# Issue of the embedding-row gathers on the GpSimd queue and the semaphore waits around it

A Trainium2 kernel in raw Bass, reviewed for correctness before it was run.

## The reference

~~~python
import numpy as np
import jax
import jax.numpy as jnp
def _softmax(x, axis=-1):
    return jax.nn.softmax(x, axis=axis)
def _gelu(x):
    return jax.nn.gelu(x, approximate=True)
def _silu(x):
    return jax.nn.silu(x)
def _sigmoid(x):
    return jax.nn.sigmoid(x)
def _layernorm(x, axis=-1, eps=1e-05):
    m = jnp.mean(x, axis=axis, keepdims=True)
    v = jnp.var(x, axis=axis, keepdims=True)
    return (x - m) / jnp.sqrt(v + eps)
def _scatter_add(tgt, idx, src, axis=0):
    return tgt.at[idx].add(src)
def _segment_sum(src, seg, n):
    return jax.ops.segment_sum(src, seg, n)
kernel_name = 'mk_rec_standalone_d1_rec_r8_900268'
def setup_inputs(seed: int=0):
    np.random.seed(seed)
    _w = jnp.asarray
    def _rec_inputs():
        import jax
        import jax.numpy as jnp
        _rk = jax.random.key(seed)
        r_price = 0.00386106 + 1.00199 * jax.random.normal(jax.random.fold_in(_rk, 1), (2048,), jnp.float32)
        r_x_cat = jnp.stack([jax.random.randint(jax.random.fold_in(jax.random.fold_in(_rk, 2), 0), (2048,), 17, 99964, jnp.int32), jax.random.randint(jax.random.fold_in(jax.random.fold_in(_rk, 2), 1), (2048,), 3, 99987, jnp.int32), jax.random.randint(jax.random.fold_in(jax.random.fold_in(_rk, 2), 2), (2048,), 1, 99978, jnp.int32), jax.random.randint(jax.random.fold_in(jax.random.fold_in(_rk, 2), 3), (2048,), 11, 99990, jnp.int32), jax.random.randint(jax.random.fold_in(jax.random.fold_in(_rk, 2), 4), (2048,), 10, 99996, jnp.int32), jax.random.randint(jax.random.fold_in(jax.random.fold_in(_rk, 2), 5), (2048,), 7, 99998, jnp.int32), jax.random.randint(jax.random.fold_in(jax.random.fold_in(_rk, 2), 6), (2048,), 5, 99990, jnp.int32), jax.random.randint(jax.random.fold_in(jax.random.fold_in(_rk, 2), 7), (2048,), 4, 99996, jnp.int32), jax.random.randint(jax.random.fold_in(jax.random.fold_in(_rk, 2), 8), (2048,), 6, 99995, jnp.int32), jax.random.randint(jax.random.fold_in(jax.random.fold_in(_rk, 2), 9), (2048,), 2, 99998, jnp.int32), jax.random.randint(jax.random.fold_in(jax.random.fold_in(_rk, 2), 10), (2048,), 0, 99993, jnp.int32), jax.random.randint(jax.random.fold_in(jax.random.fold_in(_rk, 2), 11), (2048,), 1, 12500, jnp.int32), jax.random.randint(jax.random.fold_in(jax.random.fold_in(_rk, 2), 12), (2048,), 18, 12500, jnp.int32), jax.random.randint(jax.random.fold_in(jax.random.fold_in(_rk, 2), 13), (2048,), 1, 99995, jnp.int32), jax.random.randint(jax.random.fold_in(jax.random.fold_in(_rk, 2), 14), (2048,), 0, 99998, jnp.int32), jax.random.randint(jax.random.fold_in(jax.random.fold_in(_rk, 2), 15), (2048,), 4, 99999, jnp.int32), jax.random.randint(jax.random.fold_in(jax.random.fold_in(_rk, 2), 16), (2048,), 6, 12498, jnp.int32), jax.random.randint(jax.random.fold_in(jax.random.fold_in(_rk, 2), 17), (2048,), 0, 99997, jnp.int32), jax.random.randint(jax.random.fold_in(jax.random.fold_in(_rk, 2), 18), (2048,), 16, 99994, jnp.int32), jax.random.randint(jax.random.fold_in(jax.random.fold_in(_rk, 2), 19), (2048,), 9, 99997, jnp.int32), jax.random.randint(jax.random.fold_in(jax.random.fold_in(_rk, 2), 20), (2048,), 0, 99981, jnp.int32), jax.random.randint(jax.random.fold_in(jax.random.fold_in(_rk, 2), 21), (2048,), 8, 99999, jnp.int32), jax.random.randint(jax.random.fold_in(jax.random.fold_in(_rk, 2), 22), (2048,), 0, 99988, jnp.int32), jax.random.randint(jax.random.fold_in(jax.random.fold_in(_rk, 2), 23), (2048,), 0, 99993, jnp.int32), jax.random.randint(jax.random.fold_in(jax.random.fold_in(_rk, 2), 24), (2048,), 2, 12499, jnp.int32), jax.random.randint(jax.random.fold_in(jax.random.fold_in(_rk, 2), 25), (2048,), 5, 99988, jnp.int32)], axis=0)
        return (r_price, r_x_cat)
    r_price, r_x_cat = _rec_inputs()
    def _L0_rec_setup():
        import jax, jax.numpy as jnp
        import numpy as np
        NUM_FIELDS = 26
        VOCAB = 12500
        B = 2048
        D = 64
        BM1, BM2 = (128, 64)
        TM1, TM2 = (256, 1)
        NUM_FEATS = NUM_FIELDS + 1
        NUM_INTER = NUM_FEATS * (NUM_FEATS - 1) // 2
        TOP_IN = NUM_INTER + BM2
        _IU, _JU = np.triu_indices(NUM_FEATS, k=1)
        key = jax.random.key(seed)
        ks = jax.random.split(key, 13)
        x_cat = jax.random.randint(ks[0], (NUM_FIELDS, B), 0, VOCAB)
        price = jax.random.normal(ks[1], (B,), dtype=jnp.float32)
        emb_tables = jax.random.normal(ks[2], (NUM_FIELDS, VOCAB, D), dtype=jnp.float32) * 0.05
        Wp = jax.random.normal(ks[3], (1, D), dtype=jnp.float32) * 0.1
        bp = jnp.zeros((D,), jnp.float32)
        W1 = jax.random.normal(ks[4], (D, BM1), dtype=jnp.float32) * 0.1
        b1 = jnp.zeros((BM1,), jnp.float32)
        W2 = jax.random.normal(ks[5], (BM1, BM2), dtype=jnp.float32) * 0.1
        b2 = jnp.zeros((BM2,), jnp.float32)
        Wt1 = jax.random.normal(ks[6], (TOP_IN, TM1), dtype=jnp.float32) * 0.05
        bt1 = jnp.zeros((TM1,), jnp.float32)
        Wt2 = jax.random.normal(ks[7], (TM1, TM2), dtype=jnp.float32) * 0.05
        bt2 = jnp.zeros((TM2,), jnp.float32)
        return {'x_cat': x_cat, 'price': price, 'emb_tables': emb_tables, 'Wp': Wp, 'bp': bp, 'W1': W1, 'b1': b1, 'W2': W2, 'b2': b2, 'Wt1': Wt1, 'bt1': bt1, 'Wt2': Wt2, 'bt2': bt2}
    _L0_rec_all = _L0_rec_setup()
    _L0_rec_in = {k: v for k, v in _L0_rec_all.items() if k in ('emb_tables', 'Wp', 'bp', 'W1', 'b1', 'W2', 'b2', 'Wt1', 'bt1', 'Wt2', 'bt2')}
    del _L0_rec_all
    return {'r_price': r_price, 'r_x_cat': r_x_cat, 'L0_rec_emb_tables': _L0_rec_in['emb_tables'], 'L0_rec_Wp': _L0_rec_in['Wp'], 'L0_rec_bp': _L0_rec_in['bp'], 'L0_rec_W1': _L0_rec_in['W1'], 'L0_rec_b1': _L0_rec_in['b1'], 'L0_rec_W2': _L0_rec_in['W2'], 'L0_rec_b2': _L0_rec_in['b2'], 'L0_rec_Wt1': _L0_rec_in['Wt1'], 'L0_rec_bt1': _L0_rec_in['bt1'], 'L0_rec_Wt2': _L0_rec_in['Wt2'], 'L0_rec_bt2': _L0_rec_in['bt2']}
def reference(r_price, r_x_cat, L0_rec_emb_tables, L0_rec_Wp, L0_rec_bp, L0_rec_W1, L0_rec_b1, L0_rec_W2, L0_rec_b2, L0_rec_Wt1, L0_rec_bt1, L0_rec_Wt2, L0_rec_bt2):
    import jax
    import jax.numpy as jnp
    def _L0_rec_ref(x_cat, price, emb_tables, Wp, bp, W1, b1, W2, b2, Wt1, bt1, Wt2, bt2):
        import jax, jax.numpy as jnp
        import numpy as np
        NUM_FIELDS = 26
        VOCAB = 12500
        B = 2048
        D = 64
        BM1, BM2 = (128, 64)
        TM1, TM2 = (256, 1)
        NUM_FEATS = NUM_FIELDS + 1
        NUM_INTER = NUM_FEATS * (NUM_FEATS - 1) // 2
        TOP_IN = NUM_INTER + BM2
        _IU, _JU = np.triu_indices(NUM_FEATS, k=1)
        emb = emb_tables[jnp.arange(NUM_FIELDS)[:, None], x_cat]
        emb = jnp.transpose(emb, (1, 0, 2))
        dense_embed = price[:, None] @ Wp + bp
        feats = jnp.concatenate([emb, dense_embed[:, None, :]], axis=1)
        gram = jnp.einsum('bid,bjd->bij', feats, feats)
        interactions = gram[:, _IU, _JU]
        h = jax.nn.relu(dense_embed @ W1 + b1)
        dense_out = jax.nn.relu(h @ W2 + b2)
        concat = jnp.concatenate([interactions, dense_out], axis=1)
        t = jax.nn.relu(concat @ Wt1 + bt1)
        out = (t @ Wt2 + bt2)[:, 0]
        return out
    y = _L0_rec_ref(r_x_cat, r_price, L0_rec_emb_tables, L0_rec_Wp, L0_rec_bp, L0_rec_W1, L0_rec_b1, L0_rec_W2, L0_rec_b2, L0_rec_Wt1, L0_rec_bt1, L0_rec_Wt2, L0_rec_bt2)
    return y
_drawn_inputs = setup_inputs
def setup_inputs(seed=0):
    import zlib
    import numpy as np
    out = dict(_drawn_inputs(seed))
    spreads = {'L0_rec_bp': (0.0, 0.1),
     'L0_rec_b1': (0.0, 0.1),
     'L0_rec_b2': (0.0, 0.1),
     'L0_rec_bt1': (0.0, 0.1)}
    factors = {}
    for name, (base, spread) in spreads.items():
        noise = np.random.default_rng([zlib.crc32(name.encode()), seed]).standard_normal(out[name].shape)
        drawn = base * np.exp(spread * noise) if base else spread * noise
        out[name] = jnp.asarray(drawn.astype(out[name].dtype))
    for name, factor in factors.items():
        out[name] = (out[name] * factor).astype(out[name].dtype)
    return out
~~~

## The kernel before

This version passed the check below.

~~~python
from contextlib import ExitStack
import concourse.bass as bass
from concourse import mybir
FIELDS, VOCAB, BATCH, D = 26, 12500, 2048, 64
BM1, BM2, TM1 = 128, 64, 256
P = 128
TILES = BATCH // P
SLOTS = FIELDS + 1
PAD = 32
QUAD = 32
GROUP = P // QUAD
HALF = P // 2
UNITS = 2
UNIT = HALF // UNITS
GROUPS = HALF // GROUP
ROUNDS = 4
RG = GROUPS // ROUNDS
SLABS = -(-SLOTS // GROUP)
BANK = 512
CHUNKS = [(0, 8), (8, 16), (16, 24), (24, 26)]
WARM = {TILES - 2: (0, 12, 4, 1, 1), TILES - 1: (0, 7, 3, 1, 1)}
TO_GRAM, TO_TOP = 4, 5
NPAIR = SLOTS * (SLOTS - 1) // 2
ROW = FIELDS * D
WP, BP, B1, B2, BT1, WT2, BT2 = 0, 1, 2, 3, 4, 6, 8
CONSTS = 9
def rec_kernel(nc, price, x_cat, table, consts, w1, w2, wt1_pairs, wt1_dense, out):
    fp32, i32, u32 = mybir.dt.float32, mybir.dt.int32, mybir.dt.uint32
    ALU, ACT = mybir.AluOpType, mybir.ActivationFunctionType
    with ExitStack() as ctx:
        def sb(name, shape, dt=fp32):
            return ctx.enter_context(nc.sbuf_tensor(name, shape, dt))
        def pb(name, shape):
            return ctx.enter_context(nc.psum_tensor(name, shape, fp32))
        def sem(name):
            return ctx.enter_context(nc.semaphore(name))
        raw_idx = sb("raw_idx", [P, TILES * FIELDS], i32)
        field_base = sb("field_base", [P, FIELDS], i32)
        last_base = sb("last_base", [P, FIELDS], i32)
        wrap = sb("wrap", [P, TILES * FIELDS])
        wrapped = sb("wrapped", [P, TILES * FIELDS])
        clamped = sb("clamped", [P, TILES * FIELDS])
        row_idx = sb("row_idx", [P, TILES * FIELDS], u32)
        gathered = sb("gathered", [P, TILES * ROW])
        feats = sb("feats", [P, HALF, PAD])
        gram = sb("gram", [P, SLABS * P])
        ident = sb("ident", [P, P])
        price_bc = sb("price_bc", [P, BATCH])
        dense = sb("dense", [D, P])
        hidden = sb("hidden", [BM1, P])
        dense_out = sb("dense_out", [BM2, P])
        top = sb("top", [P, 2 * P])
        scores = sb("scores", [1, BATCH])
        consts_sb = sb("consts_sb", [P, CONSTS])
        w1_sb, w2_sb = sb("w1_sb", [D, BM1]), sb("w2_sb", [BM1, BM2])
        wt1p_sb, wt1d_sb = sb("wt1p_sb", [P, SLABS * TM1]), sb("wt1d_sb", [BM2, TM1])
        def const(col, part=slice(0, P)):
            return consts_sb[part, col:col + 1]
        ps_gram = [pb(f"ps_gram{i}", [P, 2 * BANK]) for i in range(2)]
        ps_trans = [pb(f"ps_trans{i}", [P, BANK]) for i in range(2)]
        ps_mlp = [pb(f"ps_mlp{i}", [P, BANK]) for i in range(2)]
        ps_top = [ps_mlp[m][:, 0:P] for m in range(2)]
        ps_hidden = ps_mlp[0][:, P:2 * P]
        ps_dense_out = ps_mlp[0][0:BM2, 2 * P:3 * P]
        ps_score = ps_mlp[1][0:1, P:2 * P]
        first_idx_loaded = sem("first_idx_loaded")
        idx_loaded = sem("idx_loaded")
        base_made = sem("base_made")
        idx_step = sem("idx_step")
        rows_made = sem("rows_made")
        small_loaded = sem("small_loaded")
        price_loaded = sem("price_loaded")
        pairs_loaded = sem("pairs_loaded")
        ident_zeroed = sem("ident_zeroed")
        ident_made = sem("ident_made")
        feats_zeroed = sem("feats_zeroed")
        chunk_gathered = [sem(f"chunk_gathered{c}") for c in range(len(CHUNKS))]
        chunk_transposed = [sem(f"chunk_transposed{c}") for c in range(len(CHUNKS))]
        trans_evac_dve = sem("trans_evac_dve")
        trans_evac_act = sem("trans_evac_act")
        dense_made = sem("dense_made")
        dense_slot_set = sem("dense_slot_set")
        hidden_summed = sem("hidden_summed")
        hidden_made = sem("hidden_made")
        dense_out_summed = sem("dense_out_summed")
        dense_out_made = sem("dense_out_made")
        gram_done = sem("gram_done")
        gram_evac_dve = sem("gram_evac_dve")
        gram_evac_act = sem("gram_evac_act")
        top_summed = [sem(f"top_summed{m}") for m in range(2)]
        top_made = sem("top_made")
        score_summed = sem("score_summed")
        score_stored = sem("score_stored")
        out_written = sem("out_written")
        rows = table.rearrange("f v d -> (f v) d")
        NC = len(CHUNKS)
        gram_to = gram[:, :].rearrange("p (j h g s) -> p h g j s", j=SLABS, h=2, g=GROUPS, s=GROUP)
        gram_from = [ps[:, :].rearrange("p (h g s j c) -> p h g s j c", h=2, g=RG, s=GROUP, j=PAD // GROUP, c=GROUP)
                     for ps in ps_gram]
        def evacuate_gram(copy, r, quads):
            last = None
            for s in quads:
                for c in range(GROUP):
                    last = copy(gram_to[QUAD * c:QUAD * (c + 1), :, RG * r:RG * (r + 1), :, s],
                                gram_from[r % 2][QUAD * s:QUAD * (s + 1), :, :, s, 0:SLABS, c])
            return last
        def evacuate_chunk(copy, c, q):
            f0, f1 = CHUNKS[c]
            n = (f1 - f0) // 2
            src = ps_trans[c % 2][:, 0:n * P].rearrange("p (k h b) -> p h b k", k=n, h=2)
            for h in range(2):
                last = copy(feats[D * h:D * (h + 1), :, 1 + f0 + q:f1 + q:2], src[D * q:D * (q + 1), h, :, :])
            return last
        def evacuate_unit_chunk(copy, c, kk):
            f0, f1 = CHUNKS[c]
            src = ps_trans[c % 2][:, :].rearrange("p (m q h b) -> p m q h b", m=BANK // P, q=2, h=2)
            for u in range(UNITS):
                slots = [s for s in range(f0 + kk, f1, 2) if s // (FIELDS // 2) == u]
                if not slots:
                    continue
                m0, n, f = (slots[0] - f0) // 2, len(slots), 1 + 2 * (slots[0] % (FIELDS // 2))
                for h in range(2):
                    dst = feats[D * h:D * (h + 1), UNIT * u:UNIT * (u + 1), f:f + 4 * n]
                    dst = dst.rearrange("p b (m r) -> p m r b", r=4)[:, :, 0:2, :]
                    last = copy(dst, src[D * kk:D * (kk + 1), m0:m0 + n, :, h, :])
            return last
        block = ctx.enter_context(nc.Block())
        @block.sync
        def _(sp):
            sp.dma_start(raw_idx[:, 0:FIELDS], x_cat[:, 0:FIELDS]).then_inc(first_idx_loaded, 16)
            sp.dma_start(raw_idx[:, FIELDS:], x_cat[:, FIELDS:]).then_inc(idx_loaded, 16)
            sp.dma_start(price_bc[:, :], price.rearrange("(o b) -> o b", o=1).to_broadcast([P, BATCH])).then_inc(price_loaded, 16)
            sp.dma_start(wt1p_sb[:, :], wt1_pairs).then_inc(pairs_loaded, 16)
            sp.wait_ge(score_stored, TILES + 1)
            sp.dma_start(out.rearrange("(o b) -> o b", o=1), scores[:, :]).then_inc(out_written, 16)
            sp.wait_ge(out_written, 16)
        @block.gpsimd
        def _(pool):
            pool.iota(field_base[:, :], pattern=[[VOCAB, FIELDS]], base=0, channel_multiplier=0).then_inc(base_made, 1)
            for q in range(2):
                pool.wait_ge(base_made, q + 1)
                pool.iota(last_base[HALF * q:HALF * (q + 1), :], pattern=[[0, UNITS], [2 * VOCAB, FIELDS // 2]],
                          base=q * VOCAB, channel_multiplier=0).then_inc(base_made, 1)
            pool.wait_ge(base_made, 3)
            pool.memset(ident[:, :], 0.0).then_inc(ident_zeroed, 1)
            pool.wait_ge(ident_zeroed, 1)
            pool.affine_select(out=ident[:, :], in_=ident[:, :], compare_op=ALU.not_equal, fill=1.0,
                               base=0, pattern=[[-1, P]], channel_multiplier=1).then_inc(ident_made, 1)
            for t in range(TILES):
                if t == 0:
                    pool.wait_ge(rows_made, 1)
                else:
                    pool.wait_ge(rows_made, 3)
                for c, (f0, f1) in enumerate(CHUNKS):
                    if t > 0:
                        pool.wait_ge(chunk_gathered[c], 16 * (f1 - f0) * t)
                    for f in range(f0, f1):
                        at = t * FIELDS + f
                        pool.indirect_dma_start(out=gathered[:, at * D:(at + 1) * D], out_offset=None, in_=rows,
                                                in_offset=bass.IndirectOffsetOnAxis(ap=row_idx[:, at:at + 1], axis=0))\
                            .then_inc(chunk_gathered[c], 16)
        @block.scalar
        def _(act):
            act.dma_start(consts_sb[:, :], consts).then_inc(small_loaded, 16)
            act.dma_start(w1_sb[:, :], w1).then_inc(small_loaded, 16)
            act.dma_start(w2_sb[:, :], w2).then_inc(small_loaded, 16)
            act.dma_start(wt1d_sb[:, :], wt1_dense).then_inc(small_loaded, 16)
            act.wait_ge(small_loaded, 16 * 4)
            act.wait_ge(price_loaded, 16)
            act.wait_ge(feats_zeroed, 1)
            act.sem_inc(trans_evac_act, 2)
            act.sem_inc(gram_evac_act, 2)
            act.sem_inc(score_stored, 1)
            def dense_features(dst, part, first, n, t):
                return nc.scalar.activation(dst, price_bc[part, t * P + first:t * P + first + n], ACT.Identity,
                                            bias=const(BP, part), scale=const(WP, part))
            def odd_fields(c, t, evacuate=evacuate_chunk):
                act.wait_ge(chunk_transposed[c], t + 1)
                evacuate(nc.scalar.copy, c, 1).then_inc(trans_evac_act, 1)
            def gram_round(r, t):
                act.wait_ge(gram_done, ROUNDS * t + r + 1)
                evacuate_gram(nc.scalar.copy, r, (2, 3)).then_inc(gram_evac_act, 1)
            def dense_parts(t):
                dense_features(dense[:, :], slice(0, D), 0, P, t).then_inc(dense_made, 1)
                dense_features(feats[0:D, :, 0], slice(0, D), 0, HALF, t).then_inc(dense_slot_set, 1)
                dense_features(feats[D:P, :, 0], slice(D, P), HALF, HALF, t).then_inc(dense_slot_set, 1)
            def hidden_relu(t):
                act.wait_ge(hidden_summed, t + 1)
                nc.scalar.activation(hidden[:, :], ps_hidden, ACT.Relu, bias=const(B1)).then_inc(hidden_made, 1)
            def dense_out_relu(t):
                act.wait_ge(dense_out_summed, t + 1)
                nc.scalar.activation(dense_out[:, :], ps_dense_out, ACT.Relu, bias=const(B2, slice(0, BM2)))\
                    .then_inc(dense_out_made, 1)
            def top_relu(t):
                act.wait_ge(top_summed[0], t + 1)
                nc.scalar.activation(top[:, 0:P], ps_top[0], ACT.Relu, bias=const(BT1)).then_inc(top_made, 1)
            def store_scores(t):
                act.wait_ge(score_summed, t + 1)
                nc.scalar.activation(scores[:, t * P:(t + 1) * P], ps_score, ACT.Identity,
                                     bias=const(BT2, slice(0, 1))).then_inc(score_stored, 1)
            def tile(t, first=False, next_evacuate=evacuate_chunk):
                dense_parts(t)
                odd_fields(1, t)
                hidden_relu(t)
                odd_fields(2, t)
                dense_out_relu(t)
                odd_fields(3, t)
                if not first:
                    store_scores(t - 1)
                for r in range(ROUNDS):
                    gram_round(r, t)
                odd_fields(0, t + 1, evacuate=next_evacuate)
                top_relu(t)
            odd_fields(0, 0)
            tile(0, first=True)
            for t in range(1, TILES - 2):
                tile(t)
            tile(TILES - 2, next_evacuate=evacuate_unit_chunk)
            t = TILES - 1
            dense_parts(t)
            odd_fields(1, t, evacuate_unit_chunk)
            hidden_relu(t)
            dense_out_relu(t)
            store_scores(t - 1)
            for r in range(ROUNDS // 2):
                gram_round(r, t)
            odd_fields(2, t, evacuate_unit_chunk)
            odd_fields(3, t, evacuate_unit_chunk)
            for r in range(ROUNDS // 2, ROUNDS):
                gram_round(r, t)
            top_relu(t)
            store_scores(t)
        @block.vector
        def _(dve):
            steps = [0]
            def step(instruction):
                instruction.then_inc(idx_step, 1)
                steps[0] += 1
                dve.wait_ge(idx_step, steps[0])
            def clamp(a, b):
                step(nc.vector.tensor_scalar(wrap[:, a:b], raw_idx[:, a:b], 0.0, float(VOCAB), ALU.is_lt, ALU.mult))
                step(nc.vector.tensor_tensor(wrapped[:, a:b], wrap[:, a:b], raw_idx[:, a:b], ALU.add))
                step(nc.vector.tensor_scalar(clamped[:, a:b], wrapped[:, a:b], 0.0, float(VOCAB - 1), ALU.max, ALU.min))
            dve.wait_ge(first_idx_loaded, 16)
            clamp(0, FIELDS)
            dve.wait_ge(base_made, 3)
            nc.vector.tensor_tensor(row_idx[:, 0:FIELDS], clamped[:, 0:FIELDS], field_base[:, :], ALU.add)\
                .then_inc(rows_made, 1)
            dve.wait_ge(idx_loaded, 16)
            clamp(FIELDS, TILES * FIELDS)
            a, b, e = FIELDS, (TILES - 1) * FIELDS, TILES * FIELDS
            nc.vector.tensor_tensor(row_idx[:, a:b].rearrange("p (t f) -> p t f", f=FIELDS),
                                    clamped[:, a:b].rearrange("p (t f) -> p t f", f=FIELDS),
                                    field_base[:, :].rearrange("p (o f) -> p o f", o=1)
                                    .to_broadcast([P, TILES - 2, FIELDS]), ALU.add).then_inc(rows_made, 1)
            nc.vector.tensor_tensor(row_idx[:, b:e], clamped[:, b:e], last_base[:, :], ALU.add)\
                .then_inc(rows_made, 1)
            nc.vector.memset(feats[:, :, :], 0.0).then_inc(feats_zeroed, 1)
            dve.wait_ge(feats_zeroed, 1)
            dve.wait_ge(small_loaded, 16 * 4)
            dve.sem_inc(trans_evac_dve, 2)
            dve.sem_inc(gram_evac_dve, 2)
            def even_fields(c, t, evacuate=evacuate_chunk):
                dve.wait_ge(chunk_transposed[c], t + 1)
                evacuate(nc.vector.tensor_copy, c, 0).then_inc(trans_evac_dve, 1)
            def gram_round(r, t):
                dve.wait_ge(gram_done, ROUNDS * t + r + 1)
                evacuate_gram(nc.vector.tensor_copy, r, (0, 1)).then_inc(gram_evac_dve, 1)
            def top_relu(t):
                dve.wait_ge(top_summed[1], t + 1)
                nc.vector.tensor_scalar(top[:, P:2 * P], ps_top[1], const(BT1 + 1), 0.0, ALU.add, ALU.max)\
                    .then_inc(top_made, 1)
            def tile(t, next_evacuate=evacuate_chunk):
                for c in range(1, NC):
                    even_fields(c, t)
                for r in range(ROUNDS):
                    gram_round(r, t)
                even_fields(0, t + 1, next_evacuate)
                top_relu(t)
            even_fields(0, 0)
            for t in range(TILES - 2):
                tile(t)
            tile(TILES - 2, evacuate_unit_chunk)
            t = TILES - 1
            even_fields(1, t, evacuate_unit_chunk)
            for r in range(ROUNDS // 2):
                gram_round(r, t)
            even_fields(2, t, evacuate_unit_chunk)
            even_fields(3, t, evacuate_unit_chunk)
            for r in range(ROUNDS // 2, ROUNDS):
                gram_round(r, t)
            top_relu(t)
        @block.tensor
        def _(pe):
            pe.wait_ge(ident_made, 1)
            pe.wait_ge(small_loaded, 16 * 4)
            pe.wait_ge(pairs_loaded, 16)
            def keep_warm(t, place, bank):
                if t in WARM and place > 0:
                    for _ in range(WARM[t][place - 1]):
                        nc.tensor.matmul(ps_trans[bank][:, 0:TM1], ident[:, :], wt1p_sb[:, 0:TM1], start=True, stop=True)
            def transpose_chunk(t, c):
                f0, f1 = CHUNKS[c]
                pe.wait_ge(trans_evac_dve, NC * t + c + 1)
                pe.wait_ge(trans_evac_act, NC * t + c + 1)
                keep_warm(t, c, c % 2)
                pe.wait_ge(chunk_gathered[c], 16 * (f1 - f0) * (t + 1))
                for k in range((f1 - f0) // 2):
                    f = f0 + 2 * k
                    last = nc.tensor.transpose(ps_trans[c % 2][:, k * P:(k + 1) * P],
                                               gathered[:, t * ROW + f * D:t * ROW + (f + 2) * D], ident[:, :])
                last.then_inc(chunk_transposed[c], 1)
            def hidden_layer(t):
                pe.wait_ge(dense_made, t + 1)
                nc.tensor.matmul(ps_hidden, w1_sb[:, :], dense[:, :], start=True, stop=True).then_inc(hidden_summed, 1)
            def dense_out_layer(t):
                pe.wait_ge(hidden_made, t + 1)
                nc.tensor.matmul(ps_dense_out, w2_sb[:, :], hidden[:, :], start=True, stop=True)\
                    .then_inc(dense_out_summed, 1)
            def gram_rounds(t, rounds, chunks):
                if chunks == NC and t in WARM:
                    pe.wait_ge(trans_evac_dve, NC * t + NC + 1)
                    pe.wait_ge(trans_evac_act, NC * t + NC + 1)
                    keep_warm(t, TO_GRAM, 0)
                pe.wait_ge(trans_evac_dve, NC * t + chunks + 2)
                pe.wait_ge(trans_evac_act, NC * t + chunks + 2)
                pe.wait_ge(dense_slot_set, 2 * t + 2)
                for r in rounds:
                    pe.wait_ge(gram_evac_dve, ROUNDS * t + r + 1)
                    pe.wait_ge(gram_evac_act, ROUNDS * t + r + 1)
                    for g in range(RG):
                        for h in range(2):
                            at = (RG * r + g) * GROUP
                            group = feats[D * h:D * (h + 1), at:at + GROUP, :].rearrange("p s j -> p (s j)")
                            last = nc.tensor.matmul(ps_gram[r % 2][:, h * BANK + g * P:h * BANK + (g + 1) * P],
                                                    group, group, start=True, stop=True)
                    last.then_inc(gram_done, 1)
            def top_layer(t):
                for m in range(2):
                    if m == 0:
                        pe.wait_ge(dense_out_made, t + 1)
                    else:
                        pe.wait_ge(score_stored, t + 1)
                    nc.tensor.matmul(ps_top[m], wt1d_sb[:, m * P:(m + 1) * P], dense_out[:, :], start=True, stop=False)
                    if m == 0:
                        keep_warm(t, TO_TOP, 1)
                        pe.wait_ge(gram_evac_dve, ROUNDS * t + ROUNDS + 2)
                        pe.wait_ge(gram_evac_act, ROUNDS * t + ROUNDS + 2)
                    for j in range(SLABS):
                        last = nc.tensor.matmul(ps_top[m], wt1p_sb[:, j * TM1 + m * P:j * TM1 + (m + 1) * P],
                                                gram[:, j * P:(j + 1) * P], start=False, stop=(j == SLABS - 1))
                    last.then_inc(top_summed[m], 1)
            def score(t):
                pe.wait_ge(top_made, 2 * t + 2)
                for m in range(2):
                    last = nc.tensor.matmul(ps_score, const(WT2 + m), top[:, m * P:(m + 1) * P],
                                            start=(m == 0), stop=(m == 1))
                last.then_inc(score_summed, 1)
            def tile(t, first=False):
                transpose_chunk(t, 1)
                if not first:
                    score(t - 1)
                hidden_layer(t)
                transpose_chunk(t, 2)
                dense_out_layer(t)
                transpose_chunk(t, 3)
                gram_rounds(t, range(ROUNDS), NC)
                transpose_chunk(t + 1, 0)
                top_layer(t)
            transpose_chunk(0, 0)
            tile(0, first=True)
            for t in range(1, TILES - 2):
                tile(t)
            tile(TILES - 2)
            t = TILES - 1
            transpose_chunk(t, 1)
            score(t - 1)
            hidden_layer(t)
            dense_out_layer(t)
            gram_rounds(t, range(ROUNDS // 2), 2)
            transpose_chunk(t, 2)
            transpose_chunk(t, 3)
            gram_rounds(t, range(ROUNDS // 2, ROUNDS), NC)
            top_layer(t)
            score(t)
def pair_places():
    slot = [f + 1 for f in range(FIELDS)] + [0]
    places = []
    for a in range(SLOTS):
        for b in range(a + 1, SLOTS):
            i, j = sorted((slot[a], slot[b]))
            places.append((QUAD * (j % GROUP) + i, j // GROUP))
    return places
def kernel(**inputs):
    import numpy as _np
    import concourse.bacc as _bacc
    from concourse import mybir as _mybir
    from concourse.bass_utils import run_bass_kernel_spmd as _run
    x = {k: _np.asarray(v) for k, v in inputs.items()}
    wt1 = x["L0_rec_Wt1"]
    at = _np.array(pair_places())
    pairs = _np.zeros((P, SLABS, TM1), wt1.dtype)
    pairs[at[:, 0], at[:, 1]] = wt1[:NPAIR]
    consts = _np.zeros((P, CONSTS), wt1.dtype)
    for half in (0, D):
        consts[half:half + D, WP] = x["L0_rec_Wp"][0]
        consts[half:half + D, BP] = x["L0_rec_bp"]
    consts[:BM1, B1] = x["L0_rec_b1"]
    consts[:BM2, B2] = x["L0_rec_b2"]
    consts[:, BT1:BT1 + 2] = x["L0_rec_bt1"].reshape(2, P).T
    consts[:, WT2:WT2 + 2] = x["L0_rec_Wt2"].reshape(2, P).T
    consts[0, BT2] = x["L0_rec_bt2"][0]
    cat = x["r_x_cat"].reshape(FIELDS, TILES, P)
    idx = cat.transpose(2, 1, 0).copy()
    idx[:, -1] = cat[:, -1].reshape(FIELDS // 2, 2, 2, UNITS, UNIT).transpose(1, 2, 4, 3, 0).reshape(P, FIELDS)
    idx = idx.reshape(P, TILES * FIELDS)
    laid = {
        "price": x["r_price"],
        "x_cat": idx,
        "table": x["L0_rec_emb_tables"],
        "consts": consts,
        "w1": x["L0_rec_W1"], "w2": x["L0_rec_W2"],
        "wt1_pairs": pairs.reshape(P, SLABS * TM1), "wt1_dense": wt1[NPAIR:],
    }
    nc = _bacc.Bacc("TRN2", target_bir_lowering=False, num_devices=1)
    arrays, args = {}, []
    for name, a in laid.items():
        a = _np.ascontiguousarray(a)
        arrays[f"in_{name}"] = a
        args.append(nc.dram_tensor(f"in_{name}", a.shape, _mybir.dt.from_np(a.dtype), kind="ExternalInput").ap())
    out = nc.dram_tensor("out_0", (BATCH,), _mybir.dt.float32, kind="ExternalOutput").ap()
    rec_kernel(nc, *args, out)
    r = _run(nc, [arrays], core_ids=[0])
    return r.results[0]["out_0"]
~~~

## The change

The change paces the indirect gathers so that the GpSimd queue holds only a few at a time. Before issuing gather number `at`, the Pool engine waits until gather `at - PACE` has been counted on its chunk's semaphore, with `PACE = 3`. `chunk_of` and `divmod` turn the earlier gather's flat number into a tile, a field and a semaphore threshold. Destinations, row indices and everything downstream stay as they were.

~~~diff
--- before.py
+++ after.py
@@ -21,8 +21,9 @@
 WARM = {TILES - 2: (0, 12, 4, 1, 1), TILES - 1: (0, 7, 3, 1, 1)}
 TO_GRAM, TO_TOP = 4, 5
 NPAIR = SLOTS * (SLOTS - 1) // 2
 ROW = FIELDS * D
+PACE = 3
 WP, BP, B1, B2, BT1, WT2, BT2 = 0, 1, 2, 3, 4, 6, 8
 CONSTS = 9
 def rec_kernel(nc, price, x_cat, table, consts, w1, w2, wt1_pairs, wt1_dense, out):
     fp32, i32, u32 = mybir.dt.float32, mybir.dt.int32, mybir.dt.uint32
@@ -93,8 +94,10 @@
         score_stored = sem("score_stored")
         out_written = sem("out_written")
         rows = table.rearrange("f v d -> (f v) d")
         NC = len(CHUNKS)
+        def chunk_of(f):
+            return [c for c, (f0, f1) in enumerate(CHUNKS) if f0 <= f < f1][0]
         gram_to = gram[:, :].rearrange("p (j h g s) -> p h g j s", j=SLABS, h=2, g=GROUPS, s=GROUP)
         gram_from = [ps[:, :].rearrange("p (h g s j c) -> p h g s j c", h=2, g=RG, s=GROUP, j=PAD // GROUP, c=GROUP)
                      for ps in ps_gram]
         def evacuate_gram(copy, r, quads):
@@ -155,8 +158,13 @@
                     if t > 0:
                         pool.wait_ge(chunk_gathered[c], 16 * (f1 - f0) * t)
                     for f in range(f0, f1):
                         at = t * FIELDS + f
+                        if at >= PACE:
+                            paced_t, paced_f = divmod(at - PACE, FIELDS)
+                            paced_c = chunk_of(paced_f)
+                            p0, p1 = CHUNKS[paced_c]
+                            pool.wait_ge(chunk_gathered[paced_c], 16 * ((p1 - p0) * paced_t + paced_f - p0 + 1))
                         pool.indirect_dma_start(out=gathered[:, at * D:(at + 1) * D], out_offset=None, in_=rows,
                                                 in_offset=bass.IndirectOffsetOnAxis(ap=row_idx[:, at:at + 1], axis=0))\
                             .then_inc(chunk_gathered[c], 16)
         @block.scalar
~~~

## The check

The check is the build for the chip, then a run in the instruction-level simulator with its race detector on. The run must end, and the outputs must be finite and agree with the reference within bounds. The ways it can end:

A. it passes
B. a data race: two accesses to the same memory (SBUF, PSUM or DRAM) that nothing orders, a PSUM bank conflict among them
C. a semaphore race: a wait that different increments can meet, or an increment or clear that is not ordered with a wait and can change what the wait sees
D. deadlock or hang: instructions wait on each other for ever, whether the build finds the cycle, the simulator stops, or the run times out
E. NaN or inf turns up in an output or on the way
F. wrong values: finite, but they differ from the reference by more than the check allows
G. a read of memory that was never written or still holds another tile's data, or an access out of bounds
H. the build refuses the kernel: no space, an operand or instruction that the hardware rules do not allow, or a check of the builder such as low-precision accumulation
I. the chip stops the program with an error

## The review, before the run

**Threshold arithmetic.** `at = t * FIELDS + f` rises by one per gather, so `at - PACE` has always been issued already.
- For t=0, f=3 the target is field 0 of chunk 0, and the threshold is 16*(0+0-0+1)=16.
- For t=1, f=0 the target is number 23, in chunk 2, and the threshold is 16*8=128.
- For t=1, f=1 the target is number 24, in chunk 3, and the threshold is 16.
- For t=1, f=3 the target is tile 1, field 0, and the threshold is 16*(8+1)=144.

Each threshold equals the total posted once every gather on that semaphore up to the target has finished. The arithmetic is right.

**Deadlock.** Every new wait asks for counts from gathers that Pool issued earlier. Those gathers depend only on `rows_made`, which Pool has already passed. PE takes no new dependency. No cycle found.

**Who can satisfy the new wait.** This is the place that deserves the least trust. The line is `pool.wait_ge(chunk_gathered[paced_c], 16 * ((p1 - p0) * paced_t + paced_f - p0 + 1))`.

At t=0, f=3, Pool has issued fields 0, 1 and 2. All three use `chunk_gathered[0]` and each posts 16. The wait asks for 16 and is meant to be met by field 0. Up to 48 counts may be arriving from three unordered DMAs, so field 1 alone can meet it, or a mix such as 6+5+5. The Trainium skill's "DMA: Bandwidth & Descriptors" says a DMA's 16 counts come from engines that finish independently. It warns that two DMAs in flight on one semaphore can pass an intermediate wait early, and asks for one semaphore per in-flight slot.

The case recurs throughout:
- At f=4 the wait is for 32 while fields 1, 2 and 3 may be in flight.
- At f=9 the target is field 6 and the wait is for 112, while field 7 can post to the same semaphore.
- At f=10 the target is field 7 and the wait is for 128, the full chunk total. That one is clean.
- In chunk 3 the wait for field 24 asks for 16 while field 25 can also post.

Only waits aimed at the last field of a chunk are unambiguous.

**Contrast with the existing waits.** The older line `pool.wait_ge(chunk_gathered[c], 16 * (f1 - f0) * t)` asks for everything issued so far on that semaphore. It also stops the next tile's gathers from filling PE's wait for `16 * (f1 - f0) * (t + 1)`. `gathered` has room for all 16 tiles, so this line protects no buffer. Its visible job is to keep each semaphore's increments attributable to one tile's batch. The new intermediate waits give that up.

**Does data depend on it?** No reader is released by the pacing wait. PE still waits for complete chunk totals before `nc.tensor.transpose`, and each gather writes its own 64 columns. An early pass gives no wrong values, only an ambiguous wait. A detector that checks which increments can satisfy a wait still reports it. It would escape only if gathers on one queue were treated as completing in order, and in that case the older tile guard would have been unnecessary.

**Checked and found safe.**
- `row_idx`: `rows_made` of 1 gates tile 0 and `rows_made` of 3 gates the rest; unchanged.
- Semaphore totals: each gather still adds 16 once, with a maximum of 16*8*16=2048 on an eight-field chunk, as before.
- PSUM banks, `feats`, `gram`, the MLP path and the evacuation semaphores: untouched.
- Shapes, indices and numerics: the gathers' operands are identical.
- Space: `chunk_of` is build-time Python and no tensor was added.

**Chances.** A 0.11, B 0.02, C 0.83, D 0.01, E 0.00, F 0.01, G 0.01, H 0.01, I 0.00.

Forecast: C

## The result

The version failed with a semaphore race.

~~~text
SemaphoreRace: Pool (I-84) waits for semaphore $111 chunk_gathered0 >= 16, which can be met by Pool (I-75) (incremented it to 16) and also by Pool (I-81) (incremented it to 48): on hardware the wait may pass after either.
~~~

## The repair

A later version passed the same check. Against the failing version:

~~~diff
--- before.py
+++ after.py
@@ -22,7 +22,7 @@
 TO_GRAM, TO_TOP = 4, 5
 NPAIR = SLOTS * (SLOTS - 1) // 2
 ROW = FIELDS * D
-PACE = 3
+LANES = 3
 WP, BP, B1, B2, BT1, WT2, BT2 = 0, 1, 2, 3, 4, 6, 8
 CONSTS = 9
 def rec_kernel(nc, price, x_cat, table, consts, w1, w2, wt1_pairs, wt1_dense, out):
@@ -75,7 +75,7 @@
         ident_zeroed = sem("ident_zeroed")
         ident_made = sem("ident_made")
         feats_zeroed = sem("feats_zeroed")
-        chunk_gathered = [sem(f"chunk_gathered{c}") for c in range(len(CHUNKS))]
+        lane_gathered = [sem(f"lane_gathered{n}") for n in range(LANES)]
         chunk_transposed = [sem(f"chunk_transposed{c}") for c in range(len(CHUNKS))]
         trans_evac_dve = sem("trans_evac_dve")
         trans_evac_act = sem("trans_evac_act")
@@ -95,8 +95,6 @@
         out_written = sem("out_written")
         rows = table.rearrange("f v d -> (f v) d")
         NC = len(CHUNKS)
-        def chunk_of(f):
-            return [c for c, (f0, f1) in enumerate(CHUNKS) if f0 <= f < f1][0]
         gram_to = gram[:, :].rearrange("p (j h g s) -> p h g j s", j=SLABS, h=2, g=GROUPS, s=GROUP)
         gram_from = [ps[:, :].rearrange("p (h g s j c) -> p h g s j c", h=2, g=RG, s=GROUP, j=PAD // GROUP, c=GROUP)
                      for ps in ps_gram]
@@ -155,18 +153,13 @@
                 else:
                     pool.wait_ge(rows_made, 3)
                 for c, (f0, f1) in enumerate(CHUNKS):
-                    if t > 0:
-                        pool.wait_ge(chunk_gathered[c], 16 * (f1 - f0) * t)
                     for f in range(f0, f1):
                         at = t * FIELDS + f
-                        if at >= PACE:
-                            paced_t, paced_f = divmod(at - PACE, FIELDS)
-                            paced_c = chunk_of(paced_f)
-                            p0, p1 = CHUNKS[paced_c]
-                            pool.wait_ge(chunk_gathered[paced_c], 16 * ((p1 - p0) * paced_t + paced_f - p0 + 1))
+                        if at >= LANES:
+                            pool.wait_ge(lane_gathered[at % LANES], 16 * (at // LANES))
                         pool.indirect_dma_start(out=gathered[:, at * D:(at + 1) * D], out_offset=None, in_=rows,
                                                 in_offset=bass.IndirectOffsetOnAxis(ap=row_idx[:, at:at + 1], axis=0))\
-                            .then_inc(chunk_gathered[c], 16)
+                            .then_inc(lane_gathered[at % LANES], 16)
         @block.scalar
         def _(act):
             act.dma_start(consts_sb[:, :], consts).then_inc(small_loaded, 16)
@@ -312,7 +305,8 @@
                 pe.wait_ge(trans_evac_dve, NC * t + c + 1)
                 pe.wait_ge(trans_evac_act, NC * t + c + 1)
                 keep_warm(t, c, c % 2)
-                pe.wait_ge(chunk_gathered[c], 16 * (f1 - f0) * (t + 1))
+                for lane in range(LANES):
+                    pe.wait_ge(lane_gathered[lane], 16 * ((t * FIELDS + f1 - 1 - lane) // LANES + 1))
                 for k in range((f1 - f0) // 2):
                     f = f0 + 2 * k
                     last = nc.tensor.transpose(ps_trans[c % 2][:, k * P:(k + 1) * P],
~~~

## Which parts matter

Each of these was run through the same check:

- the repair without its part at lines 98 to 99 (from `def chunk_of(f):`) of the failing version: passed the check

## Why

The fault lies in the added pacing wait and in the semaphore it shares with the gathers:

`pool.wait_ge(chunk_gathered[paced_c], 16 * ((p1 - p0) * paced_t + paced_f - p0 + 1))`

It uses an intermediate count to mean "gather `at - PACE` has finished". A count names one gather only if no other increment can bring the semaphore there.

The tool's wait can be placed by counting. `chunk_gathered0 >= 16` is asked for once in the kernel. At t=0, f=3, `at` is 3, the target is field 0 of chunk 0, and the threshold is 16*(0+0-0+1)=16. The next trip asks for 32. The tile guard and PE ask for multiples of 128.

Before that wait Pool has issued fields 0, 1 and 2. All three carry `.then_inc(chunk_gathered[c], 16)` with c=0. Three increments of 16 reach 48, which is the value the message gives for I-81, so both I-75 and I-81 are among these three gathers. Nothing orders their completions. The increment meant to release Pool is field 0's, but another gather's increment can release it as well, and that is what the message states.

The same shape recurs at every target that is not the last field of its chunk. At f=9 the wait is for 112 while eight gathers on that semaphore have been issued. A target that ends its chunk is sound: at f=10 the wait is for 128, the sum of everything issued.

The earlier version passed because its waits asked for whole sums. `pool.wait_ge(chunk_gathered[c], 16 * (f1 - f0) * t)` held back the next tile's increments until the previous batch was in.

The repair gives each in-flight position its own semaphore, `lane_gathered[at % LANES]`. Before gather `at`, Pool waits for `16 * (at // LANES)`. The gathers issued earlier on that lane are `at - 3`, `at - 6` and so on, `at // 3` of them, so the wait asks for everything issued there. At most one gather per lane is in flight, and each value has one possible source. The depth of three remains, so this is a cure and not a silenced check.

PE had to follow. Its single wait becomes one per lane, for `16 * ((t * FIELDS + f1 - 1 - lane) // LANES + 1)`. For tile 0, chunk 0, the last gather is number 7, and the lanes need 3, 3 and 2 gathers, which makes eight. Lane 0's 48 is reached by gather 6. Gather 9, next on that lane, is issued only after Pool has seen 48, so PE's waits have one source too.

The old tile guard could go, because the lane wait does its work. The changes to the semaphore list, Pool's wait and increment, and PE's wait depend on one another: with any one of them alone the kernel would name a list that does not exist (not run).

Deleting `chunk_of` is cleanup. The repair without that deletion passed the check. Renaming `PACE` to `LANES` keeps the value 3 and does not by itself remove the fault.

The evidence does not settle why the tool names I-81 rather than the gather that brought the count to 32, or whether the other ambiguous waits would each be reported, since the printed message names this one alone.

## On a chip

By the Trainium skill's "DMA: Bandwidth & Descriptors", a DMA's 16 counts come from engines that finish independently, so on a chip the wait could pass before field 0's rows have landed. By the code, no data reader is released by it: PE still waits for whole chunk sums and each gather writes its own columns, so the harm to expect from the code is looser pacing: when counts from several unfinished gathers add up to the threshold, more than three gathers may be in flight. Whether that looser pacing would hurt anything is not shown.

## The review in hindsight

The review was right, and its forecast C matches the result. The deciding step was to ask who can satisfy the new wait, after the threshold arithmetic had already come out correct. It listed the gathers issued before t=0, f=3, saw that all three post to `chunk_gathered[0]`, and set the 48 possible counts against the 16 asked for. Those are the numbers in the tool's message.

It also separated sound waits from unsound ones: "Only waits aimed at the last field of a chunk are unambiguous." The repair follows the same rule, since each of Pool's lane waits asks for all that Pool has issued on that lane.

Its point that an early pass gives no wrong values agrees with its low chances for a data race or wrong output. Its reading of the old tile guard as the line that kept increments attributable fits the earlier pass. No real flaw shows.

## What to carry to other kernels

When a change adds a wait on a semaphore that several DMAs in flight increment, list every increment already issued on it at that point. Check that the wait asks for the full sum of them, leaving out only those issued after that sum had been seen, and that nothing further is issued on the semaphore until it has been reached; an intermediate value among DMAs in flight together does not say which DMA finished, even when the threshold arithmetic is correct. To throttle to N transfers in flight, give each of the N positions its own semaphore, wait for the full sum on it before reusing the position, and recompute the consumers' waits per position.
